# A change to a kernel

A Trainium2 kernel in raw Bass. Each change is traced through the code before it is run; then its result is given, and at the end why.

## The inputs

From the reference program:

~~~python
kernel_name = 'mk_adj_preln_d4_adj_r2_c5be8b'
~~~

The reference program's inputs, by name, type and shape:

~~~text
x: float32 [5000, 128]
adj: float32 [5000, 5000]
L0_gnn_h0: float32 [5000, 128]
L0_gnn_y: float32 [5000, 16]
L1_gnn_gcn_w: float32 [128, 128]
L1_gnn_gcn_b: float32 [128]
L1_gnn_ln_g: float32 [128]
L1_gnn_ln_b: float32 [128]
L1_gnn_w_in: float32 [128, 512]
L1_gnn_conv_w: float32 [256, 4]
L1_gnn_conv_b: float32 [256]
L1_gnn_w_xp: float32 [256, 40]
L1_gnn_w_dt: float32 [8, 256]
L1_gnn_b_dt: float32 [256]
L1_gnn_A_log: float32 [256, 16]
L1_gnn_D_skip: float32 [256]
L1_gnn_w_out: float32 [256, 128]
L2_gnn_weight: float32 [128, 128]
L2_gnn_bias: float32 [128]
L3_gnn_W: float32 [128, 128]
L3_gnn_B: float32 [128]
~~~

## The kernel

This version passes the check below. Parts that the changes do not touch are left out, as marked.

~~~python
from contextlib import ExitStack
import concourse.bass as bass
from concourse import mybir
FP32, BF16, FP16 = mybir.dt.float32, mybir.dt.bfloat16, mybir.dt.float16
FP8, U32, I32 = mybir.dt.float8e4, mybir.dt.uint32, mybir.dt.int32
ALU, ACT, AX = mybir.AluOpType, mybir.ActivationFunctionType, mybir.AxisListType
N = 5000
P = 128
D = 128
CLS = 16
T = -(-N // P)
NP = T * P
W = 512
NB = NP // W
BT = W // P
# ... lines 16 to 19 left out
HS = 4096.0
# ... lines 21 to 29 left out
TINY = 1e-30
MAXNORM = 1.0 - 1e-5
ATANH_MAX = 6.10303382275888
DATA = ["x", "adj", "L0_gnn_h0", "L0_gnn_y"]
def chain(eng, sem):
    count = [0]
    def link(ins):
        count[0] += 1
        ins.then_inc(sem, 1)
        eng.wait_ge(sem, count[0])
    return link
ROOT_SCALE = 2.0 ** 36
class Memory:
    def __init__(self, nc, ctx):
        def sb(name, shape, dt):
            return ctx.enter_context(nc.sbuf_tensor(name, shape, dt))
        self.x = sb("x_cur", [P, T, D], FP32)
        self.agg = sb("agg", [P, T, D], FP32)
        self.hh = sb("h_halves", [P, T, HP], FP16)
        self.rows = sb("row_sum", [P, T], FP32)
# ... lines 50 to 55 left out
        self.acc = [ctx.enter_context(nc.psum_tensor(f"ps{k}", [P, 2, W], FP32)) for k in range(4)]
        self.adj8 = nc.dram_tensor("adj_compact", (NB, P, T * W // 2), BF16, kind="Internal").ap()
        self.b_rows = nc.dram_tensor("b_rows", (2, ST * W), FP32, kind="Internal").ap()
def setup(nc, m, a):
    with ExitStack() as ctx:
        sem = lambda name: ctx.enter_context(nc.semaphore(name))
# ... lines 62 to 64 left out
        block = ctx.enter_context(nc.Block())
        @block.sync
        def _(sp):
            sp.dma_start(m.x[:, :, :], a["x"].rearrange("p (t d) -> p t d", d=D)).then_inc(x_in, 16)
            sp.dma_start(yt[:, :], a["L0_gnn_y"]).then_inc(y_in, 16)
            sp.wait_ge(x_in, 16)
        @block.gpsimd
        def _(pool):
            pool.memset(m.ident[:, :], 0.0).then_inc(zeroed, 1)
            pool.wait_ge(zeroed, 1)
            pool.affine_select(out=m.ident[:, :], in_=m.ident[:, :], compare_op=ALU.not_equal, fill=1.0,
                               base=0, pattern=[[-1, P]], channel_multiplier=1).then_inc(made, 1)
            pool.wait_ge(made, 1)
        @block.vector
        def _(dve):
            dve.memset(m.ones[:, :], 1.0)
            dve.memset(m.hh[:, :, 2 * D:HP], 1.0)
            dve.wait_ge(y_in, 16)
            dve.scalar_tensor_tensor(out=junk[:, :], in0=yt[:, :], scalar=1.0, in1=yt[:, :],
                                     op0=ALU.is_equal, op1=ALU.not_equal, accum_out=m.ybad[:, :]).then_inc(bad, 1)
            dve.wait_ge(bad, 1)
def rsqrt_newton(dve, link, out, y0, v, tmp, floor_scale):
    link(dve.tensor_tensor(tmp, y0, y0, ALU.mult))
    link(dve.tensor_tensor(tmp, tmp, v, ALU.mult))
    link(dve.tensor_scalar(tmp, tmp, -0.5 * floor_scale, 1.5 * floor_scale, ALU.mult, ALU.add))
    link(dve.tensor_tensor(out, tmp, y0, ALU.mult))
GT = T // 5
def layernorm(nc, ctx, m, tag, halves):
    sem = lambda name: ctx.enter_context(nc.semaphore(f"{name}_{tag}"))
    small = lambda name, *shape: ctx.enter_context(nc.sbuf_tensor(f"{name}_{tag}", [P, T, *shape], FP32))
    stats, mv = small("stats", 6), small("mv", 2)
    var, lnv, y0, tmp, rstd, shift = (small(s) for s in ("var", "lnv", "y0", "tmp", "rstd", "shift"))
    step, ln_done, var_ready, y0_ready, shift_ready, h_ready, high_ready, halves_ready = (
        sem(s) for s in ("step", "ln_done", "var_ready", "y0_ready", "shift_ready", "h_ready", "high_ready", "halves_ready"))
    def on_vector(dve):
        for t in range(T):
            last = dve.bn_stats(stats[:, t, :], m.x[:, t, :])
        link = chain(dve, step)
        link(last)
        for t in range(T):
            last = dve.bn_aggr(mv[:, t, :], stats[:, t, :])
        link(last)
        dve.tensor_scalar(var[:, :], mv[:, :, 1], LN_EPS, None, ALU.add).then_inc(var_ready, 1)
        dve.wait_ge(y0_ready, 1)
        rsqrt_newton(dve, link, rstd[:, :], y0[:, :], var[:, :], tmp[:, :], HS)
        dve.scalar_tensor_tensor(out=shift[:, :], in0=mv[:, :, 0], scalar=-1.0, in1=rstd[:, :],
                                 op0=ALU.mult, op1=ALU.mult).then_inc(shift_ready, 1)
        if halves:
            for g in range(T // GT):
                at = slice(g * GT, (g + 1) * GT)
                dve.wait_ge(h_ready, g + 1)
                dve.tensor_copy(m.hh[:, at, 0:D], m.agg[:, at, :]).then_inc(high_ready, 1)
                dve.wait_ge(high_ready, g + 1)
# ... lines 118 to 124 stand in the diff
        act.activation(y0[:, :], lnv[:, :], ACT.Exp, scale=-0.5).then_inc(y0_ready, 1)
        act.wait_ge(shift_ready, 1)
        for g in range(T // GT):
# ... lines 128 to 134 stand in the diff
        block = ctx.enter_context(nc.Block())
        @block.vector
        def _(dve):
            on_vector(dve)
        @block.scalar
        def _(act):
            on_scalar(act)
def aggregate_masked(nc, m, a):
    KC = CH * W
    NPAIR = T // 2
    with ExitStack() as ctx:
        sem = lambda name: ctx.enter_context(nc.semaphore(name))
        sb = lambda name, shape, dt: ctx.enter_context(nc.sbuf_tensor(name, shape, dt))
        adj = sb("adj32", [P, RING, KC], FP32)
        bits = sb("bits", [P, RING, KC], FP8)
        masked = sb("masked", [P, 4, 2, W], BF16)
# ... lines 151 to 154 left out
        yb = sb("y_block", [CLS, W], BF16)
# ... lines 156 to 162 left out
        norm_on_vector, norm_on_scalar, halves_ready = layernorm(nc, ctx, m, "l0", halves=True)
        chunks_of = a["adj"]
        block = ctx.enter_context(nc.Block())
        @block.sync
        def _(sp):
            sp.dma_start(yt[:, :], a["L0_gnn_y"]).then_inc(y_in, 16)
            with sp.Fori(0, NB) as ib:
                for k in range(NCH):
                    sp.wait_ge(counted, ib * NCH + k + 1)
                    sp.wait_ge(bits_ready, ib * NCH + k + 1)
                    sp.dma_start(adj[:, k % RING, :],
                                 chunks_of[bass.ds(ib, 1), :, k * KC:(k + 1) * KC].rearrange("b p n -> (b p) n")
                                 ).then_inc(adj_in[k % RING], 16)
                sp.wait_ge(x_step, ib * 4 + 4)
                sp.dma_start(h0[:, :, :], a["L0_gnn_h0"].rearrange("p (b t d) -> b p t d", t=BT, d=D)[bass.ds(ib, 1)]
                             .rearrange("b p t d -> (b p) t d")).then_inc(h0_in, 16)
        @block.scalar
        def _(act):
            act.sem_inc(counted, RING)
            act.wait_ge(y_in, 16)
            act.activation(y16[:, :], yt[:, :], ACT.Copy).then_inc(y16_ready, 1)
            norm_on_scalar(act)
            act.wait_ge(y16_ready, 1)
            with act.Fori(0, NB) as ib:
                act.wait_ge(pair_ready, ib * NPAIR + 1)
                act.activation(yb[:, :], y16[:, bass.ds(ib * W, W)], ACT.Copy).then_inc(yb_ready, 1)
# ... lines 189 to 197 left out
                for b in range(2):
                    act.activation(low[:, b, :, :], m.acc[b][:, :, D:2 * D], ACT.Copy).then_inc(low_ready, 1)
        @block.vector
        def _(dve):
# ... lines 202 to 207 left out
            with dve.Fori(0, NB) as ib:
                for k in range(NCH):
# ... lines 210 to 216 left out
                    for j in range(CH // 2):
# ... lines 218 to 221 left out
                        dve.tensor_tensor(masked[:, q % 4, :, :],
                                          bits[:, r, j * 2 * W:(j + 1) * 2 * W].rearrange("p (s n) -> p s n", s=2),
                                          m.acc[2 + q % 2][:, :, :], ALU.mult).then_inc(pair_masked, 1)
# ... lines 225 to 235 left out
                dve.tensor_scalar(inv[:, :], inv[:, :], 0.9 / HS, None, ALU.mult).then_inc(r_step, 1)
        @block.tensor
        def _(pe):
# ... lines 239 to 246 left out
            def gather(ib, q):
# ... lines 248 to 250 left out
                if 2 * q % GT == 0:
                    pe.wait_ge(halves_ready, 2 * q // GT + 1)
# ... lines 253 to 266 left out
        def _(pool):
            pool.sem_inc(x_step, 4)
            pool.wait_ge(halves_ready, T // GT)
            with pool.Fori(0, NB) as ib:
                at = bass.ds(ib * BT, BT)
# ... lines 272 to 286 left out
def aggregate_compact(nc, m, counting, tag):
    width = HW if counting else 2 * D
    KQ = QT * W
    with ExitStack() as ctx:
        sem = lambda name: ctx.enter_context(nc.semaphore(f"{name}_{tag}"))
# ... lines 292 to 295 left out
        if counting:
            norm_on_vector, norm_on_scalar, halves_ready = layernorm(nc, ctx, m, tag, halves=True)
        else:
            sb = lambda name, *shape: ctx.enter_context(nc.sbuf_tensor(f"tail_{name}", [P, *shape], FP32))
            s_blk, relu, squares = sb("s_blk", BT, D), sb("relu", BT, D), sb("squares", 2, BT, D)
            norm2, lnv, y0, tmp, rs, norm = (sb(n, 2, BT) for n in ("norm2", "lnv", "y0", "tmp", "rs", "norm"))
            arg, coef = sb("arg", BT), sb("coef", BT)
# ... lines 303 to 305 left out
        block = ctx.enter_context(nc.Block())
# ... lines 307 to 319 left out
        def tail_on_vector(dve, ib):
            TAIL = 11
            count = [0]
            def link(ins):
                count[0] += 1
                ins.then_inc(tail_step, 1)
                dve.wait_ge(tail_step, ib * TAIL + count[0])
# ... lines 327 to 340 left out
            rows = m.x[:, bass.ds(ib * BT, BT), :]
            dve.tensor_tensor(rows, rows, relu[:, :, :], ALU.add).then_inc(x_ready, 1)
        @block.sync
        def _(sp):
            with sp.Fori(0, NB) as ib:
                for k in range(4):
                    sp.wait_ge(bits_used, ib * 4 + (k + 1))
                    sp.dma_start(bits[:, k, :].bitcast(BF16),
                                 m.adj8[bass.ds(ib, 1), :, k * KQ // 2:(k + 1) * KQ // 2].rearrange("b p n -> (b p) n")
                                 ).then_inc(bits_in[k], 16)
# ... lines 351 to 370 left out
        def _(act):
            if counting:
                norm_on_scalar(act)
            with act.Fori(0, NB // 2) as pair:
                for par in range(2):
                    ib = pair * 2 + par
                    act.wait_ge(bits_used, ib * 4 + 8)
                    act.wait_ge(acc_free, ib + 1)
                    for b in range(2):
                        act.activation(low[:, 2 * par + b, :, :], m.acc[2 * par + b][:, :, D:2 * D], ACT.Copy).then_inc(low_ready, 1)
                    if not counting:
                        tail_on_scalar(act, ib)
        @block.vector
        def _(dve):
# ... lines 385 to 389 left out
            with dve.Fori(0, NB // 2) as pair:
                for par in range(2):
                    ib = pair * 2 + par
                    for b in range(2):
                        dve.wait_ge(low_ready, ib * 2 + (b + 1))
                        to = m.agg[:, bass.ds(ib * BT + 2 * b, 2), :] if counting else s_blk[:, 2 * b:2 * b + 2, :]
# ... lines 396 to 402 left out
def after_l0(nc, m, a, tag):
    with ExitStack() as ctx:
        sem = lambda name: ctx.enter_context(nc.semaphore(name))
# ... lines 406 to 408 left out
        block = ctx.enter_context(nc.Block())
        @block.sync
        def _(sp):
            sp.dma_start(h0[:, :, :], a["L0_gnn_h0"].rearrange("p (t d) -> p t d", d=D)).then_inc(h0_in, 16)
        @block.vector
        def _(dve):
            link = chain(dve, step)
            link(dve.tensor_scalar(r[:, :], m.rows[:, :], L1_FLOOR, None, ALU.max))
            link(dve.reciprocal(r[:, :], r[:, :]))
            link(dve.tensor_scalar(r[:, :], r[:, :], 0.9 / HS, None, ALU.mult))
            link(dve.tensor_tensor(m.agg[:, :, :], m.agg[:, :, :], r[:, :].unsqueeze(2).to_broadcast([P, T, D]), ALU.mult))
            link(dve.tensor_tensor(m.x[:, :, :], m.x[:, :, :], m.agg[:, :, :], ALU.add))
            dve.wait_ge(h0_in, 16)
            link(dve.scalar_tensor_tensor(out=m.x[:, :, :], in0=h0[:, :, :], scalar=0.1, in1=m.x[:, :, :],
                                          op0=ALU.mult, op1=ALU.add))
RG = 8
PE_LAG = 3
def mamba(nc, m, a, agg_scale, tag):
    with ExitStack() as ctx:
        def sem(name):
            return ctx.enter_context(nc.semaphore(f"{name}_{tag}"))
        def sb(name, shape, dt=FP32):
            return ctx.enter_context(nc.sbuf_tensor(f"{name}_{tag}", shape, dt))
# ... lines 432 to 441 left out
        var, lnv, y0, tmp, rstd, shift = (sb(s, [P, BT]) for s in ("var", "lnv", "y0", "tmp", "rstd", "shift"))
# ... lines 443 to 452 left out
        a_ready, bx_ready, c_ready, scan_done = sem("a_ready"), sem("bx_ready"), sem("c_ready"), sem("scan_done")
# ... lines 454 to 459 left out
        block = ctx.enter_context(nc.Block())
# ... lines 461 to 494 left out
        def _(pool):
            pool.sem_inc(bx_ready, 8)
            pool.memset(pick[:, :], 0.0).then_inc(pick0, 1)
            rows = pick[:, :].rearrange("k (n p) -> k n p", p=P)
# ... lines 499 to 526 left out
        def _(act):
# ... lines 528 to 620 left out
            def body(c, q, front, back):
                for u in range(UN):
# ... lines 623 to 625 left out
                    act.activation(da[:, u % RG, :], dts[:, q, u // ST, :], ACT.Exp,
                                   scale=decay[:, u:u + 1]).then_inc(a_ready, 1)
# ... lines 628 to 633 left out
        def _(dve):
# ... lines 635 to 649 left out
            def save_states(c, g):
                dve.wait_ge(scan_done, c * UN + (4 * g + 12))
                at = 4 * g % RG
# ... lines 653 to 666 left out
            def add_out(c):
                dve.wait_ge(out_full, c + 1)
                at = m.x[:, c * BT:(c + 1) * BT, :] if isinstance(c, int) else m.x[:, bass.ds(c * BT, BT), :]
# ... lines 670 to 706 left out
            def convolve(f, h, part):
                n = 8 * f + 4 * h
                if part == 0:
# ... lines 710 to 712 left out
                    dve.tensor_scalar(cv[:, h, :], xc[:, h, 0:W], conv_w[:, TAPS * h:TAPS * h + 1], conv_b[:, h:h + 1],
                                      ALU.mult, ALU.add).then_inc(conv_step, 1)
                for k in ((1,), (2, 3))[part]:
                    dve.wait_ge(conv_step, n + k)
                    dve.scalar_tensor_tensor(out=cv[:, h, :], in0=xc[:, h, k:k + W],
                                             scalar=conv_w[:, TAPS * h + k:TAPS * h + k + 1], in1=cv[:, h, :],
                                             op0=ALU.mult, op1=ALU.add).then_inc(conv_step, 1)
            def c_minus_first(f, q):
                dve.wait_ge(c_step, 3 * f + 1)
                dve.tensor_tensor(bc[32:64, :], bc[32:64, :], c_parts[32:64, q, :], ALU.subtract)
                dve.tensor_tensor(bc[64:96, :], bc[64:96, :], c_parts[64:96, q, :], ALU.subtract).then_inc(c_sub, 1)
            def c_minus_second(f, q):
                dve.wait_ge(c_step, 3 * f + 2)
                dve.tensor_tensor(bc[64:96, :], bc[64:96, :], c_parts[64:96, q, :], ALU.subtract).then_inc(c_sub, 1)
# ... lines 727 to 760 left out
        def _(pe):
# ... lines 762 to 799 left out
            def spread_c(c, q, u):
# ... lines 801 to 804 left out
                pe.matmul(c_bank[u // 2 % 2][:, u % 2, :], pick[:, n * P:(n + 1) * P], c_parts[:, q, :],
                          start=True, stop=True).then_inc(c_ready, 1)
# ... lines 807 to 820 left out
            def body(c, q, front, back):
                for u in range(UN):
# ... lines 823 to 825 left out
                    elif back:
                        add_state(c - 1, UN + u - PE_LAG)
                    if back and u == 9:
                        output(c - 1)
                    if front:
                        front_step(c + 1, 1 - q, u)
            for u in range(UN):
                front_step(0, 0, u)
            chunks(pe, body)
            for u in range(UN - PE_LAG, UN):
                add_state(NB - 1, u)
            output(NB - 1)
def hyperbolic_in(nc, m, a, tag):
# ... lines 839 to 859 stand in the diff
            sp.dma_start(bias[:, :], a["L2_gnn_bias"]).then_inc(w_in_, 16)
        @block.tensor
# ... lines 862 to 867 stand in the diff
                    mm = pe.transpose(m.acc[0][:, ib % 2, t * P:(t + 1) * P], m.agg[:, ib * BT + t, :], m.ident[:, :])
                mm.then_inc(t_full, 1)
            transposes(0)
            for ib in range(NB):
                r = ib % 2
                if ib + 1 < NB:
# ... lines 874 to 946 stand in the diff
                ts(S("poly"), S("sq"), 1 / 15, ALU.mult, 1 / 13, ALU.add)
                for k in (11, 9, 7, 5, 3, 1):
                    tt(S("poly"), S("poly"), S("sq"), ALU.mult)
                    ts(S("poly"), S("poly"), 1 / k, ALU.add)
                tt(S("poly"), S("poly"), n, ALU.mult)
                tt(S("poly"), S("poly"), out, ALU.subtract)
# ... lines 953 to 1012 stand in the diff
        sem = lambda name: ctx.enter_context(nc.semaphore(f"{name}_{tag}"))
        v2, r2, lnv, y0, tmp, rs_v, n_v, rs_r, n_r, th = (sb(n) for n in ("v2", "r2", "lnv", "y0", "tmp", "rsv", "nv", "rsr", "nr", "th"))
        big = ctx.enter_context(nc.sbuf_tensor(f"o_big_{tag}", [P, T, D], FP32))
        step, for_act, for_dve = sem("step"), sem("for_act"), sem("for_dve")
        block = ctx.enter_context(nc.Block())
        @block.scalar
        def _(act):
            act.activation(big[:, :, :], m.agg[:, :, :], ACT.Square, scale=scale).then_inc(for_dve, 1)
            act.wait_ge(for_act, 1)
            act.activation(m.agg[:, :, :], m.agg[:, :, :], ACT.Relu, scale=scale).then_inc(for_dve, 1)
            act.wait_ge(for_dve, 2)
            act.activation(big[:, :, :], m.agg[:, :, :], ACT.Square).then_inc(for_dve, 1)
            for k, v in enumerate((v2, r2)):
                act.wait_ge(for_act, 2 + k)
                act.activation(lnv[:, :], v[:, :], ACT.Ln, scale=ROOT_SCALE).then_inc(for_dve, 1)
                act.wait_ge(for_dve, 4 + 2 * k)
                act.activation(y0[:, :], lnv[:, :], ACT.Exp, scale=-0.5).then_inc(for_dve, 1)
            act.wait_ge(for_act, 4)
            act.activation(th[:, :], n_r[:, :], ACT.Tanh).then_inc(for_dve, 1)
        @block.vector
        def _(dve):
            link = chain(dve, step)
            dve.wait_ge(for_dve, 1)
            dve.reduce_sum(v2[:, :], big[:, :, :], axis=AX.X).then_inc(for_act, 1)
            dve.wait_ge(for_dve, 3)
            link(dve.reduce_sum(r2[:, :], big[:, :, :], axis=AX.X))
            for k, (v, rs, n) in enumerate(((v2, rs_v, n_v), (r2, rs_r, n_r))):
                dve.tensor_scalar(v[:, :], v[:, :], TINY, None, ALU.max).then_inc(for_act, 1)
                dve.wait_ge(for_dve, 5 + 2 * k)
                link(dve.tensor_scalar(y0[:, :], y0[:, :], ROOT_SCALE ** 0.5, None, ALU.mult))
                rsqrt_newton(dve, link, rs[:, :], y0[:, :], v[:, :], tmp[:, :], 1.0)
                link(dve.tensor_tensor(n[:, :], v[:, :], rs[:, :], ALU.mult))
            link(dve.tensor_scalar(rs_v[:, :], rs_v[:, :], ATANH_MAX, 1.0, ALU.mult, ALU.min))
            dve.tensor_tensor(n_r[:, :], n_r[:, :], rs_v[:, :], ALU.mult).then_inc(for_act, 1)
            dve.wait_ge(for_dve, 8)
            link(dve.tensor_scalar(th[:, :], th[:, :], MAXNORM, None, ALU.min))
            link(dve.tensor_tensor(th[:, :], th[:, :], rs_r[:, :], ALU.mult))
            link(dve.tensor_tensor(m.agg[:, :, :], m.agg[:, :, :], th[:, :].unsqueeze(2).to_broadcast([P, T, D]), ALU.mult))
            link(dve.tensor_tensor(m.x[:, :, :], m.x[:, :, :], m.agg[:, :, :], ALU.add))
def judge(nc, m):
    with ExitStack() as ctx:
        sb = lambda name, shape: ctx.enter_context(nc.sbuf_tensor(name, shape, FP32))
        sem = lambda name: ctx.enter_context(nc.semaphore(name))
        n1, n0, tot, odd = sb("n_one", [P, NB]), sb("n_nonzero", [P, NB]), sb("tot_row", [1, NB + 1]), sb("odd", [1, 1])
        step, diff_ready, summed = sem("j_step"), sem("diff_ready"), sem("summed")
        block = ctx.enter_context(nc.Block())
        @block.vector
        def _(dve):
            link = chain(dve, step)
            link(dve.reduce_sum(n0[:, :], m.nz[:, :].rearrange("p (b k) -> p b k", k=NCH), axis=AX.X))
            link(dve.reduce_sum(n1[:, :], m.cnt1[:, :].rearrange("p (b k) -> p b k", k=BT), axis=AX.X))
            dve.tensor_tensor(n0[:, :], n0[:, :], n1[:, :], ALU.subtract).then_inc(diff_ready, 1)
            dve.wait_ge(summed, 1)
            link(dve.tensor_copy(tot[:, :], m.acc[0][0:1, 0, 0:NB + 1]))
            link(dve.reduce_sum(odd[:, :], tot[:, :], axis=AX.X))
            link(dve.tensor_scalar(odd[:, :], odd[:, :], 0.5, None, ALU.is_gt))
            link(dve.tensor_copy(m.flag[:, :], odd[:, :]))
        @block.tensor
        def _(pe):
            pe.wait_ge(diff_ready, 1)
            pe.matmul(m.acc[0][0:1, 0, 0:NB], m.ones[:, :], n0[:, :], start=True, stop=True)
            pe.matmul(m.acc[0][0:1, 0, NB:NB + 1], m.ones[0:CLS, :], m.ybad[:, :], start=True, stop=True).then_inc(summed, 1)
# ... lines 1075 to 1077 left out
        block = ctx.enter_context(nc.Block())
        @block.sync
        def _(sp):
            sp.dma_start(out.rearrange("p (t d) -> p t d", d=D), m.x[:, :, :]).then_inc(stored, 16)
            sp.wait_ge(stored, 16)
MASKED, PLAIN, SENSITIVE = "masked", "plain", "sensitive"
def aggregate_any(nc, m, a, mode, tag):
    KC = CH * W
    with ExitStack() as ctx:
        sem = lambda name: ctx.enter_context(nc.semaphore(f"{name}_{tag}"))
        sb = lambda name, shape: ctx.enter_context(nc.sbuf_tensor(f"{name}_{tag}", shape, FP32))
# ... lines 1089 to 1101 left out
        block = ctx.enter_context(nc.Block())
        @block.sync
        def _(sp):
            if mode == MASKED:
                sp.dma_start(yt[:, :], a["L0_gnn_y"]).then_inc(y_in, 16)
            with sp.Fori(0, NB) as ib:
                for k in range(NCH):
                    sp.wait_ge(wts_used if mode == PLAIN else adj_used, ib * NCH + (k + 1))
                    sp.dma_start(adj[:, k % 2, :], a["adj"][bass.ds(ib, 1), :, k * KC:(k + 1) * KC]
                                 .rearrange("b p n -> (b p) n")).then_inc(adj_in[k % 2], 16)
        @block.tensor
        def _(pe):
            pe.sem_inc(wts_used, 2)
            pe.wait_ge(src_ready, 1)
            with pe.Fori(0, NB) as ib:
                pe.wait_ge(acc_free, ib + 1)
                for k in range(NCH):
# ... lines 1119 to 1131 left out
                    for j in range(CH):
                        for it in range(BT):
                            at = j * W + it * P
# ... lines 1135 to 1144 left out
        def _(act):
            act.activation(src[:, :, :], m.agg[:, :, :], ACT.Copy).then_inc(src_ready, 1)
# ... lines 1147 to 1151 left out
            if mode == SENSITIVE:
                with act.Fori(0, NB) as ib:
                    for k in range(NCH):
# ... lines 1155 to 1157 left out
                        act.activation(inv[:, :], inv[:, :], ACT.Exp, scale=-2.0).then_inc(exp_ready, 1)
        @block.vector
        def _(dve):
# ... lines 1161 to 1167 left out
            with dve.Fori(0, NB) as ib:
                if mode == MASKED:
                    dve.memset(abs_sum[:, :], 0.0).then_inc(abs_step, 1)
                for k in range(NCH) if mode != PLAIN else ():
                    dve.wait_ge(adj_in[k % 2], (ib * (NCH // 2) + (k // 2 + 1)) * 16)
                    dve.wait_ge(wts_used, ib * NCH + (k + 1))
                    if mode == MASKED:
                        for j in range(CH // 2):
                            dve.wait_ge(labels_ready, ib * (T // 2) + (k * CH // 2 + j + 2))
                            at = slice(2 * j * W, 2 * (j + 1) * W)
                            dve.tensor_tensor(wts[:, k % 2, at].rearrange("p (s n) -> p s n", s=2),
                                              adj[:, k % 2, at].rearrange("p (s n) -> p s n", s=2),
                                              m.acc[2 + j][:, :, :], ALU.mult).then_inc(labels_used, 1)
# ... lines 1181 to 1184 left out
                        for j in range(CH):
# ... lines 1186 to 1191 left out
                            dve.tensor_tensor(abs_sum[:, :], abs_sum[:, :], magnitude[:, :], ALU.add).then_inc(abs_step, 1)
                    else:
# ... lines 1194 to 1196 left out
                        dve.tensor_tensor(wts[:, k % 2, :], wts[:, k % 2, :], adj[:, k % 2, :], ALU.add).then_inc(sens_step, 1)
# ... lines 1198 to 1200 left out
                        dve.tensor_scalar(inv[:, :], inv[:, :], -1.0, None, ALU.add).then_inc(inv_ready, 1)
# ... lines 1202 to 1214 left out
def message(nc, m, a):
    with ExitStack() as ctx:
        sem = lambda name: ctx.enter_context(nc.semaphore(name))
        sb = lambda name, shape: ctx.enter_context(nc.sbuf_tensor(name, shape, FP32))
        w3, b3 = sb("l3_w", [P, D]), sb("l3_b", [P, D])
        blk, blk_t = sb("l3_blk", [P, BT * D]), sb("l3_blk_t", [P, W])
        w3_in, blk_ready, t_full, t_free, mx_full, mx_free = (
            sem("w3_in"), sem("l3_blk_ready"), sem("l3_t_full"), sem("l3_t_free"), sem("l3_mx_full"), sem("l3_mx_free"))
        block = ctx.enter_context(nc.Block())
        @block.sync
        def _(sp):
            sp.dma_start(w3[:, :], a["L3_gnn_W"]).then_inc(w3_in, 16)
            sp.dma_start(b3[:, :], a["L3_gnn_B"]).then_inc(w3_in, 16)
        @block.scalar
        def _(act):
            with act.Fori(0, NB) as ib:
                act.wait_ge(mx_free, ib + 1)
                act.activation(blk[:, :], m.agg[:, bass.ds(ib * BT, BT), :], ACT.Copy, scale=1.0 / HS).then_inc(blk_ready, 1)
                act.wait_ge(t_full, ib + 1)
                act.activation(blk_t[:, :], m.acc[0][:, 0, :], ACT.Copy).then_inc(t_free, 1)
        @block.tensor
        def _(pe):
            pe.wait_ge(w3_in, 32)
            with pe.Fori(0, NB) as ib:
                pe.wait_ge(blk_ready, ib + 1)
                for t in range(BT):
                    mm = pe.transpose(m.acc[0][:, 0, t * P:(t + 1) * P], blk[:, t * D:(t + 1) * D], m.ident[:, :])
                mm.then_inc(t_full, 1)
                pe.wait_ge(t_free, ib + 1)
                for t in range(BT):
                    mm = pe.matmul(m.acc[1][:, 0, t * P:(t + 1) * P], blk_t[:, t * P:(t + 1) * P], w3[:, :], start=True, stop=True)
                mm.then_inc(mx_full, 1)
        @block.vector
        def _(dve):
            dve.sem_inc(mx_free, 1)
            dve.wait_ge(w3_in, 32)
            with dve.Fori(0, NB) as ib:
                dve.wait_ge(mx_full, ib + 1)
                dve.tensor_tensor(m.agg[:, bass.ds(ib * BT, BT), :], m.acc[1][:, 0, :].rearrange("p (t d) -> p t d", d=D),
                                  b3[:, :].unsqueeze(1).to_broadcast([P, BT, D]), ALU.add).then_inc(mx_free, 1)
def add_agg(nc, m):
    with ExitStack() as ctx:
        added = ctx.enter_context(nc.semaphore("added"))
        block = ctx.enter_context(nc.Block())
        @block.vector
        def _(dve):
            dve.tensor_tensor(m.x[:, :, :], m.x[:, :, :], m.agg[:, :, :], ALU.add).then_inc(added, 1)
            dve.wait_ge(added, 1)
def clear_semaphores(nc):
    used = sorted(nc.released_uncleared_semaphores)
    block = nc.Block()
    with block:
        @block.gpsimd
        def _(pool):
            pool.sem_clear(range(used[0], used[-1] + 1))
        @block.scalar
        def _(act):
            act.nop()
        @block.tensor
        def _(pe):
            pe.nop()
        @block.vector
        def _(dve):
            dve.nop()
        @block.sync
        def _(sp):
            sp.nop()
def reload_x(nc, m, a):
    with ExitStack() as ctx:
        x_again = ctx.enter_context(nc.semaphore("x_again"))
        block = ctx.enter_context(nc.Block())
        @block.sync
        def _(sp):
            sp.dma_start(m.x[:, :, :], a["x"].rearrange("p (t d) -> p t d", d=D)).then_inc(x_again, 16)
            sp.wait_ge(x_again, 16)
def binary_path(nc, m, a):
    setup(nc, m, a)
# ... lines 1292 to 1298 stand in the diff
    clear_semaphores(nc)
    reload_x(nc, m, a)
    layernorm_phase(nc, m, "g0")
    aggregate_any(nc, m, a, MASKED, "g0")
    after_l0(nc, m, a, "any")
# ... lines 1304 to 1310 stand in the diff
    layernorm_phase(nc, m, "g3")
    message(nc, m, a)
    aggregate_any(nc, m, a, SENSITIVE, "g3")
    add_agg(nc, m)
def program(nc, a, out):
    with ExitStack() as ctx:
        m = Memory(nc, ctx)
        binary_path(nc, m, a)
        judge(nc, m)
        store_x(nc, m, out, "fast")
        other = nc.values_load(m.flag[0:1, 0:1], min_val=0, max_val=1)
        with nc.If(other > 0):
            general_path(nc, m, a)
            store_x(nc, m, out, "any")
def laid_out(x):
    import numpy as np
    rows = np.zeros((NP, x.shape[1]), x.dtype)
    rows[:N] = x
    return np.ascontiguousarray(rows.reshape(T, P, x.shape[1]).transpose(1, 0, 2).reshape(P, -1))
def halves(v):
# ... lines 1331 to 1335 left out
def kernel(**inputs):
# ... lines 1337 to 1342 left out
    adj = np.ascontiguousarray(adj.reshape(NB, W, T, P).transpose(0, 3, 2, 1).reshape(NB, P, T * W))
# ... lines 1344 to 1347 left out
    arrays = {
# ... lines 1349 to 1351 left out
        "L1_gnn_w_in": g["L1_gnn_w_in"], "L1_gnn_conv_w": halves(g["L1_gnn_conv_w"]), "L1_gnn_conv_b": halves(g["L1_gnn_conv_b"]),
        "w_cb": halves(np.concatenate([c_cols, b_cols] * 3, axis=1)), "w_r": halves(dt_cols),
        "L1_gnn_w_dt": g["L1_gnn_w_dt"], "L1_gnn_b_dt": halves(g["L1_gnn_b_dt"]), "L1_gnn_A_log": halves(g["L1_gnn_A_log"]),
# ... lines 1355 to 1364 left out
~~~

## The check

Each version is built for the chip and then run in the instruction-level simulator with its race detector on. The run must end, and the outputs must be finite and agree with the reference within bounds. A version can fail by a data race, a semaphore race, a deadlock, NaN or inf, wrong values, a read of memory that it has not written, or a refusal by the build. The simulator fills memory that was never written with NaN and refuses most reads of bytes that still belong to an earlier tile. The race detector takes semaphore waits and drains, with what follows from them, as order. Queue order serves between TensorE's matmuls and transposes, except in the row-tile case below; on another engine it does not order a compute instruction's write after an earlier compute instruction's read, whatever the distance. It also counts as data races, when nothing orders them, two engines on one PSUM bank and 32-partition quadrant, reads included; two matmuls from different row tiles of one tiling mode into one bank and quadrant; and two Pool instructions in which different Q7 cores both read or both write the same 16 partitions, the cores being counted from each operand's start partition. A wait on an engine's compute instruction covers its earlier compute instructions. Most reads of SBUF or PSUM bytes last written under another tensor's name are refused, padding included.

## Change 1, to the kernel above

~~~diff
--- before.py
+++ after.py
@@ -118,7 +118,7 @@
                 dve.tensor_tensor(m.hh[:, at, D:2 * D], m.agg[:, at, :], m.hh[:, at, 0:D],
                                   ALU.subtract).then_inc(halves_ready, 1)
             dve.wait_ge(halves_ready, T // GT)
-    def on_scalar(act):
+    def on_scalar(act, after_group=None):
         act.wait_ge(var_ready, 1)
         act.activation(lnv[:, :], var[:, :], ACT.Ln).then_inc(ln_done, 1)
         act.wait_ge(ln_done, 1)
@@ -128,7 +128,9 @@
             for t in range(g * GT, (g + 1) * GT):
                 last = act.activation(m.agg[:, t, :], m.x[:, t, :], ACT.Relu, scale=rstd[:, t:t + 1], bias=shift[:, t:t + 1])
             last.then_inc(h_ready, 1)
-    return on_vector, on_scalar, halves_ready
+            if after_group:
+                after_group(g)
+    return on_vector, on_scalar, (halves_ready if halves else h_ready)
 def layernorm_phase(nc, m, tag):
     with ExitStack() as ctx:
         on_vector, on_scalar, _ = layernorm(nc, ctx, m, tag, halves=False)
@@ -839,21 +841,29 @@
     with ExitStack() as ctx:
         sem = lambda name: ctx.enter_context(nc.semaphore(f"{name}_{tag}"))
         sb = lambda name, shape: ctx.enter_context(nc.sbuf_tensor(f"{name}_{tag}", shape, FP32))
-        names = ("xn2", "mn2", "dot", "hn2", "lnv", "y0", "tmp", "rs_x", "n_x", "rs_m", "n_m", "at_x", "at_h", "rs_h",
-                 "n_h", "lp", "lm", "sq", "poly", "mask", "arg", "th", "alpha", "x2", "xy", "num_a", "num_b", "den", "c1", "c2", "coef")
+        names = ("at_x", "at_h", "lp", "lm", "sq", "poly", "mask", "alpha", "x2", "xy", "num_a", "num_b", "den", "c1", "c2",
+                 "hn2", "cross", "h_y0", "h_tmp", "rs_h", "n_h")
         s = {n: sb(f"l2_{n}", [P, T]) for n in names}
-        big = sb("l2_big", [P, T, D])
-        w_t, bias = sb("l2_w", [P, D]), sb("l2_bias", [P, D])
-        b_sq = sb("l2_bsq", [P, D])
-        b1 = {n: sb(f"l2b_{n}", [P, 1]) for n in ("n2", "lnv", "y0", "tmp", "rs", "n", "th", "beta", "y2")}
-        blk_t = sb("l2_blk_t", [P, 2, W])
+        norm2, lnv, y0, tmp, rs, norm = (sb(f"l2_{n}", [P, 2 * T + 1]) for n in ("norm2", "lnv", "y0", "tmp", "rs", "norm"))
+        OF_X, OF_M, OF_B = slice(0, T), slice(T, 2 * T), slice(2 * T, 2 * T + 1)
+        dot, arg, th = sb("l2_dot", [P, T]), sb("l2_arg", [P, T + 1]), sb("l2_th", [P, T + 1])
+        beta, y2 = sb("l2_beta", [P, 1]), sb("l2_y2", [P, 1])
+        mx, bias_part = sb("l2_mx", [P, T, D]), sb("l2_bias_part", [P, T, D])
+        w_t, bias, b_sq = sb("l2_w", [P, D]), sb("l2_bias", [P, D]), sb("l2_bsq", [P, D])
+        blk_t, h_sq, mx_sq, mx_b = sb("l2_blk_t", [P, 2, W]), sb("l2_h_sq", [P, 2, BT, D]), sb("l2_mx_sq", [P, 2, BT, D]), sb("l2_mx_b", [P, 2, BT, D])
         w_in_, step, for_act, for_dve = sem("l2_w_in"), sem("l2_step"), sem("l2_for_act"), sem("l2_for_dve")
-        t_full, t_free, mx_full, mx_free = sem("t_full"), sem("t_free"), sem("mx_full"), sem("mx_free")
+        t_full, t_free, mx_full, mx_copied = sem("t_full"), sem("t_free"), sem("mx_full"), sem("mx_copied")
+        h_sq_ready, mx_sq_ready, mx_b_ready, reduced = sem("h_sq_ready"), sem("mx_sq_ready"), sem("mx_b_ready"), sem("reduced")
+        c_ready, bias_part_ready, sum_step, high_ready, halves_ready = (
+            sem("c_ready"), sem("bias_part_ready"), sem("sum_step"), sem("high_ready"), sem("halves_ready"))
+        norm_on_vector, norm_on_scalar, h_ready = layernorm(nc, ctx, m, f"hyper_{tag}", halves=False)
         block = ctx.enter_context(nc.Block())
         S = lambda n: s[n][:, :]
-        B = lambda n: b1[n][:, :]
-        wide = lambda ap: ap.unsqueeze(2).to_broadcast([P, T, D])
-        bias_w = bias[:, :].unsqueeze(1).to_broadcast([P, T, D])
+        rows = lambda ib: slice(ib * BT, (ib + 1) * BT)
+        by_tile = lambda ap: ap.rearrange("p (t d) -> p t d", d=D)
+        bias_on = lambda n: bias[:, :].unsqueeze(1).to_broadcast([P, n, D])
+        HAS = BT * NB // GT
+        PER = NB // HAS
         @block.sync
         def _(sp):
             sp.dma_start(w_t[:, :], a["L2_gnn_weight"]).then_inc(w_in_, 16)
@@ -862,6 +872,7 @@
         def _(pe):
             pe.wait_ge(w_in_, 32)
             def transposes(ib):
+                pe.wait_ge(h_ready, ib // PER + 1)
                 if ib >= 2:
                     pe.wait_ge(t_free, ib - 1)
                 for t in range(BT):
@@ -874,73 +885,80 @@
                     transposes(ib + 1)
                 pe.wait_ge(t_free, ib + 1)
                 if ib >= 2:
-                    pe.wait_ge(mx_free, ib - 1)
+                    pe.wait_ge(mx_copied, ib - 1)
+                    pe.wait_ge(mx_sq_ready, ib - 1)
                 for t in range(BT):
                     mm = pe.matmul(m.acc[1][:, r, t * P:(t + 1) * P], blk_t[:, r, t * P:(t + 1) * P], w_t[:, :], start=True, stop=True)
                 mm.then_inc(mx_full, 1)
+        @block.gpsimd
+        def _(pool):
+            def squares(ib):
+                pool.wait_ge(h_ready, ib // PER + 1)
+                if ib >= 2:
+                    pool.wait_ge(reduced, 3 * (ib - 2) + 1)
+                pool.tensor_tensor(h_sq[:, ib % 2, :, :], m.agg[:, rows(ib), :], m.agg[:, rows(ib), :], ALU.mult).then_inc(h_sq_ready, 1)
+            pool.wait_ge(w_in_, 32)
+            squares(0)
+            for ib in range(NB):
+                if ib + 1 < NB:
+                    squares(ib + 1)
+                pool.wait_ge(mx_copied, ib + 1)
+                if ib >= 2:
+                    pool.wait_ge(reduced, 3 * (ib - 2) + 3)
+                pool.tensor_tensor(mx_b[:, ib % 2, :, :], mx[:, rows(ib), :], bias_on(BT), ALU.mult).then_inc(mx_b_ready, 1)
+            pool.wait_ge(c_ready, 1)
+            for g in range(T // GT):
+                at = slice(g * GT, (g + 1) * GT)
+                pool.tensor_tensor(bias_part[:, at, :], bias_on(GT), s["c2"][:, at].unsqueeze(2).to_broadcast([P, GT, D]),
+                                   ALU.mult).then_inc(bias_part_ready, 1)
         @block.scalar
         def _(act):
-            act.activation(big[:, :, :], m.agg[:, :, :], ACT.Square, scale=1.0 / HS).then_inc(for_dve, 1)
-            for ib in range(NB):
-                act.wait_ge(t_full, ib + 1)
-                if ib >= 2:
-                    act.wait_ge(mx_full, ib - 1)
-                act.activation(blk_t[:, ib % 2, :], m.acc[0][:, ib % 2, :], ACT.Copy, scale=1.0 / HS).then_inc(t_free, 1)
-            turn = [0]
-            def take(n=1):
-                turn[0] += n
-                act.wait_ge(for_act, turn[0])
-            done = [1]
-            def give(ins):
-                done[0] += 1
+            def products(g):
+                for ib in range(g * PER, (g + 1) * PER):
+                    act.wait_ge(t_full, ib + 1)
+                    if ib >= 2:
+                        act.wait_ge(mx_full, ib - 1)
+                    act.activation(blk_t[:, ib % 2, :], m.acc[0][:, ib % 2, :], ACT.Copy, scale=1.0 / HS).then_inc(t_free, 1)
+                for ib in range(g * PER, (g + 1) * PER):
+                    act.wait_ge(mx_full, ib + 1)
+                    if ib >= 2:
+                        act.wait_ge(reduced, 3 * (ib - 2) + 2)
+                    act.activation(mx_sq[:, ib % 2, :, :], by_tile(m.acc[1][:, ib % 2, :]), ACT.Square).then_inc(mx_sq_ready, 1)
+            norm_on_scalar(act, lambda g: products(g - 1) if g else None)
+            products(HAS - 1)
+            def give(ins, n):
                 ins.then_inc(for_dve, 1)
-                act.wait_ge(for_dve, done[0])
-            take()
-            act.wait_ge(mx_free, NB)
-            give(act.activation(big[:, :, :], m.agg[:, :, :], ACT.Square))
-            for v, lnv, y0 in ((S("xn2"), S("lnv"), S("y0")), (S("mn2"), S("lnv"), S("y0")), (B("n2"), B("lnv"), B("y0"))):
-                take()
-                give(act.activation(lnv, v, ACT.Ln, scale=ROOT_SCALE))
-                give(act.activation(y0, lnv, ACT.Exp, scale=-0.5))
-            take()
-            give(act.activation(S("lp"), S("n_x"), ACT.Ln, bias=1.0))
-            give(act.activation(S("lm"), S("n_x"), ACT.Ln, scale=-1.0, bias=1.0))
-            take()
-            give(act.activation(S("th"), S("arg"), ACT.Tanh))
-            give(act.activation(B("th"), B("n"), ACT.Tanh))
-            take()
-            give(act.activation(big[:, :, :], m.agg[:, :, :], ACT.Square))
-            take()
-            give(act.activation(S("lnv"), S("hn2"), ACT.Ln, scale=ROOT_SCALE))
-            give(act.activation(S("y0"), S("lnv"), ACT.Exp, scale=-0.5))
-            take()
-            give(act.activation(S("lp"), S("n_h"), ACT.Ln, bias=1.0))
-            give(act.activation(S("lm"), S("n_h"), ACT.Ln, scale=-1.0, bias=1.0))
-            take()
-            give(act.activation(m.hh[:, :, 0:D], m.agg[:, :, :], ACT.Copy))
+                act.wait_ge(for_dve, n)
+            act.wait_ge(for_act, 1)
+            give(act.activation(lnv[:, :], norm2[:, :], ACT.Ln, scale=ROOT_SCALE), 1)
+            give(act.activation(y0[:, :], lnv[:, :], ACT.Exp, scale=-0.5), 2)
+            act.wait_ge(for_act, 2)
+            give(act.activation(S("lp"), norm[:, OF_X], ACT.Ln, bias=1.0), 3)
+            give(act.activation(S("lm"), norm[:, OF_X], ACT.Ln, scale=-1.0, bias=1.0), 4)
+            act.wait_ge(for_act, 3)
+            give(act.activation(th[:, :], arg[:, :], ACT.Tanh), 5)
+            act.wait_ge(for_act, 4)
+            give(act.activation(S("lp"), S("hn2"), ACT.Ln, scale=ROOT_SCALE), 6)
+            give(act.activation(S("h_y0"), S("lp"), ACT.Exp, scale=-0.5), 7)
+            act.wait_ge(for_act, 5)
+            give(act.activation(S("lp"), S("n_h"), ACT.Ln, bias=1.0), 8)
+            give(act.activation(S("lm"), S("n_h"), ACT.Ln, scale=-1.0, bias=1.0), 9)
+            for g in range(T // GT):
+                at = slice(g * GT, (g + 1) * GT)
+                act.wait_ge(sum_step, 2 * g + 2)
+                act.activation(m.hh[:, at, 0:D], m.agg[:, at, :], ACT.Copy).then_inc(high_ready, 1)
         @block.vector
         def _(dve):
+            norm_on_vector(dve)
             link = chain(dve, step)
-            got = [0]
-            def hand(ins):
-                got[0] += 1
+            def tt(out, x, y, op):
+                link(dve.tensor_tensor(out, x, y, op))
+            def ts(out, x, s1, op0, s2=None, op1=ALU.bypass):
+                link(dve.tensor_scalar(out, x, s1, s2, op0, op1) if s2 is not None else dve.tensor_scalar(out, x, s1, None, op0))
+            def hand(ins, n):
                 ins.then_inc(for_act, 1)
-                dve.wait_ge(for_act, got[0])
-            back = [0]
-            def take(n=1):
-                back[0] += n
-                dve.wait_ge(for_dve, back[0])
-            tt = lambda out, x, y, op: link(dve.tensor_tensor(out, x, y, op))
-            ts = lambda out, x, s1, op0, s2=None, op1=ALU.bypass: link(dve.tensor_scalar(out, x, s1, s2, op0, op1)
-                                                                      if s2 is not None else dve.tensor_scalar(out, x, s1, None, op0))
-            def root(v, y0, tmp, rs, n):
-                hand(dve.tensor_scalar(v, v, TINY, None, ALU.max))
-                take(2)
-                ts(y0, y0, ROOT_SCALE ** 0.5, ALU.mult)
-                rsqrt_newton(dve, link, rs, y0, v, tmp, 1.0)
-                tt(n, v, rs, ALU.mult)
+                dve.wait_ge(for_act, n)
             def artanh(n, out):
-                take(2)
                 tt(out, S("lp"), S("lm"), ALU.subtract)
                 ts(out, out, 0.5, ALU.mult)
                 tt(S("sq"), n, n, ALU.mult)
@@ -953,60 +971,91 @@
                 ts(S("mask"), n, 0.25, ALU.is_lt)
                 tt(S("poly"), S("poly"), S("mask"), ALU.mult)
                 tt(out, out, S("poly"), ALU.add)
-            take()
+            def reduce(ib):
+                to = slice(T + ib * BT, T + (ib + 1) * BT)
+                dve.wait_ge(h_sq_ready, ib + 1)
+                dve.reduce_sum(norm2[:, rows(ib)], h_sq[:, ib % 2, :, :], axis=AX.X).then_inc(reduced, 1)
+                dve.wait_ge(mx_sq_ready, ib + 1)
+                dve.reduce_sum(norm2[:, to], mx_sq[:, ib % 2, :, :], axis=AX.X).then_inc(reduced, 1)
+                dve.wait_ge(mx_b_ready, ib + 1)
+                dve.reduce_sum(dot[:, rows(ib)], mx_b[:, ib % 2, :, :], axis=AX.X).then_inc(reduced, 1)
+            dve.wait_ge(w_in_, 32)
+            tt(b_sq[:, :], bias[:, :], bias[:, :], ALU.mult)
+            link(dve.reduce_sum(norm2[:, OF_B], b_sq[:, :], axis=AX.X))
             for ib in range(NB):
                 dve.wait_ge(mx_full, ib + 1)
-                dve.tensor_copy(m.agg[:, ib * BT:(ib + 1) * BT, :],
-                                m.acc[1][:, ib % 2, :].rearrange("p (t d) -> p t d", d=D)).then_inc(mx_free, 1)
-            hand(dve.reduce_sum(S("xn2"), big[:, :, :], axis=AX.X))
-            dve.wait_ge(w_in_, 32)
-            take()
-            link(dve.reduce_sum(S("mn2"), big[:, :, :], axis=AX.X))
-            tt(big[:, :, :], m.agg[:, :, :], bias_w, ALU.mult)
-            link(dve.reduce_sum(S("dot"), big[:, :, :], axis=AX.X))
-            tt(b_sq[:, :], bias[:, :], bias[:, :], ALU.mult)
-            link(dve.reduce_sum(B("n2"), b_sq[:, :], axis=AX.X))
-            root(S("xn2"), S("y0"), S("tmp"), S("rs_x"), S("n_x"))
-            root(S("mn2"), S("y0"), S("tmp"), S("rs_m"), S("n_m"))
-            root(B("n2"), B("y0"), B("tmp"), B("rs"), B("n"))
-            hand(dve.tensor_scalar(S("n_x"), S("n_x"), 1.0 - 1e-7, None, ALU.min))
-            artanh(S("n_x"), S("at_x"))
-            tt(S("arg"), S("n_m"), S("rs_x"), ALU.mult)
-            hand(dve.tensor_tensor(S("arg"), S("arg"), S("at_x"), ALU.mult))
-            take(2)
-            ts(S("alpha"), S("th"), MAXNORM, ALU.min)
-            tt(S("alpha"), S("alpha"), S("rs_m"), ALU.mult)
-            ts(B("beta"), B("th"), MAXNORM, ALU.min)
-            tt(B("beta"), B("beta"), B("rs"), ALU.mult)
-            tt(B("y2"), B("beta"), B("beta"), ALU.mult)
-            tt(B("y2"), B("y2"), B("n2"), ALU.mult)
+                dve.tensor_copy(mx[:, rows(ib), :], by_tile(m.acc[1][:, ib % 2, :])).then_inc(mx_copied, 1)
+                if ib:
+                    reduce(ib - 1)
+            reduce(NB - 1)
+            dve.wait_ge(reduced, 3 * NB)
+            ts(norm2[:, OF_X], norm2[:, OF_X], 1.0 / HS ** 2, ALU.mult)
+            hand(dve.tensor_scalar(norm2[:, :], norm2[:, :], TINY, None, ALU.max), 1)
+            dve.wait_ge(for_dve, 2)
+            ts(y0[:, :], y0[:, :], ROOT_SCALE ** 0.5, ALU.mult)
+            rsqrt_newton(dve, link, rs[:, :], y0[:, :], norm2[:, :], tmp[:, :], 1.0)
+            tt(norm[:, :], norm2[:, :], rs[:, :], ALU.mult)
+            hand(dve.tensor_scalar(norm[:, OF_X], norm[:, OF_X], 1.0 - 1e-7, None, ALU.min), 2)
+            dve.wait_ge(for_dve, 4)
+            artanh(norm[:, OF_X], S("at_x"))
+            tt(arg[:, OF_X], norm[:, OF_M], rs[:, OF_X], ALU.mult)
+            tt(arg[:, OF_X], arg[:, OF_X], S("at_x"), ALU.mult)
+            hand(dve.tensor_copy(arg[:, T:T + 1], norm[:, OF_B]), 3)
+            dve.wait_ge(for_dve, 5)
+            ts(th[:, :], th[:, :], MAXNORM, ALU.min)
+            tt(S("alpha"), th[:, OF_X], rs[:, OF_M], ALU.mult)
+            tt(beta[:, :], th[:, T:T + 1], rs[:, OF_B], ALU.mult)
+            tt(y2[:, :], beta[:, :], beta[:, :], ALU.mult)
+            tt(y2[:, :], y2[:, :], norm2[:, OF_B], ALU.mult)
             tt(S("x2"), S("alpha"), S("alpha"), ALU.mult)
-            tt(S("x2"), S("x2"), S("mn2"), ALU.mult)
-            tt(S("xy"), S("alpha"), S("dot"), ALU.mult)
-            ts(S("xy"), S("xy"), B("beta"), ALU.mult, 2.0, ALU.mult)
-            ts(S("num_a"), S("xy"), B("y2"), ALU.add, 1.0, ALU.add)
+            tt(S("x2"), S("x2"), norm2[:, OF_M], ALU.mult)
+            tt(S("xy"), S("alpha"), dot[:, :], ALU.mult)
+            ts(S("xy"), S("xy"), beta[:, :], ALU.mult, 2.0, ALU.mult)
+            ts(S("num_a"), S("xy"), y2[:, :], ALU.add, 1.0, ALU.add)
             ts(S("num_b"), S("x2"), -1.0, ALU.mult, 1.0, ALU.add)
-            ts(S("den"), S("x2"), B("y2"), ALU.mult, 1.0, ALU.add)
+            ts(S("den"), S("x2"), y2[:, :], ALU.mult, 1.0, ALU.add)
             tt(S("den"), S("den"), S("xy"), ALU.add)
             ts(S("den"), S("den"), 1e-15, ALU.max)
             link(dve.reciprocal(S("den"), S("den")))
             tt(S("c1"), S("num_a"), S("alpha"), ALU.mult)
             tt(S("c1"), S("c1"), S("den"), ALU.mult)
-            ts(S("c2"), S("num_b"), B("beta"), ALU.mult)
+            ts(S("c2"), S("num_b"), beta[:, :], ALU.mult)
             tt(S("c2"), S("c2"), S("den"), ALU.mult)
-            tt(m.agg[:, :, :], m.agg[:, :, :], wide(S("c1")), ALU.mult)
-            tt(big[:, :, :], bias_w, wide(S("c2")), ALU.mult)
-            hand(dve.tensor_tensor(m.agg[:, :, :], m.agg[:, :, :], big[:, :, :], ALU.add))
-            take()
-            link(dve.reduce_sum(S("hn2"), big[:, :, :], axis=AX.X))
-            root(S("hn2"), S("y0"), S("tmp"), S("rs_h"), S("n_h"))
-            hand(dve.tensor_scalar(S("n_h"), S("n_h"), MAXNORM, None, ALU.min))
+            tt(S("hn2"), S("c1"), norm2[:, OF_M], ALU.mult)
+            tt(S("cross"), S("c2"), dot[:, :], ALU.mult)
+            ts(S("cross"), S("cross"), 2.0, ALU.mult)
+            tt(S("hn2"), S("hn2"), S("cross"), ALU.add)
+            tt(S("hn2"), S("hn2"), S("c1"), ALU.mult)
+            tt(S("cross"), S("c2"), S("c2"), ALU.mult)
+            ts(S("cross"), S("cross"), norm2[:, OF_B], ALU.mult)
+            tt(S("hn2"), S("hn2"), S("cross"), ALU.add)
+            hand(dve.tensor_scalar(S("hn2"), S("hn2"), TINY, None, ALU.max), 4)
+            dve.wait_ge(for_dve, 7)
+            ts(S("h_y0"), S("h_y0"), ROOT_SCALE ** 0.5, ALU.mult)
+            rsqrt_newton(dve, link, S("rs_h"), S("h_y0"), S("hn2"), S("h_tmp"), 1.0)
+            tt(S("n_h"), S("hn2"), S("rs_h"), ALU.mult)
+            hand(dve.tensor_scalar(S("n_h"), S("n_h"), MAXNORM, None, ALU.min), 5)
+            dve.wait_ge(for_dve, 9)
             artanh(S("n_h"), S("at_h"))
-            tt(S("coef"), S("at_h"), S("rs_h"), ALU.mult)
-            ts(S("coef"), S("coef"), HS, ALU.mult)
-            hand(dve.tensor_tensor(m.agg[:, :, :], m.agg[:, :, :], wide(S("coef")), ALU.mult))
-            take()
-            link(dve.tensor_tensor(m.hh[:, :, D:2 * D], m.agg[:, :, :], m.hh[:, :, 0:D], ALU.subtract))
+            tt(S("at_h"), S("at_h"), S("rs_h"), ALU.mult)
+            ts(S("at_h"), S("at_h"), HS, ALU.mult)
+            tt(S("c2"), S("c2"), S("at_h"), ALU.mult)
+            dve.tensor_tensor(S("c1"), S("c1"), S("at_h"), ALU.mult).then_inc(c_ready, 1)
+            dve.wait_ge(c_ready, 1)
+            def low_half(g):
+                at = slice(g * GT, (g + 1) * GT)
+                dve.wait_ge(high_ready, g + 1)
+                dve.tensor_tensor(m.hh[:, at, D:2 * D], m.agg[:, at, :], m.hh[:, at, 0:D], ALU.subtract).then_inc(halves_ready, 1)
+            for g in range(T // GT):
+                at = slice(g * GT, (g + 1) * GT)
+                dve.tensor_tensor(m.agg[:, at, :], mx[:, at, :], s["c1"][:, at].unsqueeze(2).to_broadcast([P, GT, D]),
+                                  ALU.mult).then_inc(sum_step, 1)
+                dve.wait_ge(sum_step, 2 * g + 1)
+                dve.wait_ge(bias_part_ready, g + 1)
+                dve.tensor_tensor(m.agg[:, at, :], m.agg[:, at, :], bias_part[:, at, :], ALU.add).then_inc(sum_step, 1)
+                if g:
+                    low_half(g - 1)
+            low_half(T // GT - 1)
 def hyperbolic_out(nc, m, scale, tag):
     with ExitStack() as ctx:
         sb = lambda name: ctx.enter_context(nc.sbuf_tensor(f"o_{name}_{tag}", [P, T], FP32))
@@ -1292,7 +1341,6 @@
     aggregate_masked(nc, m, a)
     aggregate_compact(nc, m, True, "l1")
     mamba(nc, m, a, 1.0 / HS, "fast")
-    layernorm_phase(nc, m, "l2")
     hyperbolic_in(nc, m, a, "fast")
     aggregate_compact(nc, m, False, "l2")
 def general_path(nc, m, a):
@@ -1304,7 +1352,6 @@
     layernorm_phase(nc, m, "g1")
     aggregate_any(nc, m, a, PLAIN, "g1")
     mamba(nc, m, a, 1.0 / HS, "any")
-    layernorm_phase(nc, m, "g2")
     hyperbolic_in(nc, m, a, "any")
     aggregate_any(nc, m, a, PLAIN, "g2")
     hyperbolic_out(nc, m, 1.0 / HS, "any")
~~~

### Trace

1. Hunks in order.
- `layernorm`: `on_scalar` gains `after_group(g)`, called after each `h_ready` increment; with `halves=False` it returns `h_ready`.
- `hyperbolic_in` allocations: `norm2` and kin `[P, 2T+1]`, `mx`, `bias_part` `[P,T,D]`, two-slot `h_sq`, `mx_sq`, `mx_b`; new semaphores; `HAS`, `PER`; layernorm folded in.
- PE `transposes` waits `h_ready`.
- PE matmul waits `mx_copied` and `mx_sq_ready`; new Pool block; ScalarE `products(g)` reads `m.acc[0]` and `m.acc[1]`; ScalarE tail rewritten with fixed counts.
- VectorE: copy of `m.acc[1]` into `mx`, `reduce(ib)`, closed form for `hn2`, grouped writes of `m.agg` and `m.hh`.
- Both paths drop their `layernorm_phase` call.

2. Constants. T = 40, NP = 5120, NB = 10, BT = 4, GT = 8. `HAS = 4*10//8 = 5`, `PER = 2`. Group g normalises tiles 8g..8g+7, which are blocks 2g and 2g+1. `h_ready >= ib//2 + 1` gives 1 for ib = 0, 1, then 3 for ib = 5 and 5 for ib = 9, the last increment. The counts agree.

3. Space. `bias_part` adds 40*128*4 = 20480 bytes per partition over the old `big`. The three two-slot buffers add 3*4096 = 12288, and the layernorm smalls about 2240. The total cannot be formed, since `HP` and lines 50 to 55 are left out. The semaphore count on the general path cannot be formed either.

4. Banks. `m.acc[k]` is `[P, 2, W]` fp32, and 512*4 = 2048 bytes is one bank per slot. So `m.acc[1][:, r, :]` is one whole bank on all four quadrants.

5. ScalarE order. Relu group 0; group 1; `products(0)`; group 2; `products(1)`; group 3; `products(2)`; group 4; `products(3)`; `products(4)`. `products(0)` runs Copy blk 0 (`t_full>=1`), Copy blk 1 (`t_full>=2`), Square 0 (`mx_full>=1`), Square 1 (`mx_full>=2`).

6. Can the streams wait on each other for ever? PE runs tr(0), tr(1), then mm(0) after `t_free>=1`, tr(2) after `h_ready>=2` and `t_free>=1`, then mm(1) after `t_free>=2`. `h_ready` reaches 2 before `products(0)` starts, so Square 1 obtains `mx_full>=2`.
Next, tr(3) needs `t_free>=2`. mm(2) needs `t_free>=3`, `mx_copied>=1` and `mx_sq_ready>=1`. In `products(1)`, Copy 2 needs `mx_full>=1` and Copy 3 needs `mx_full>=2`, both met.
Square 2 needs `reduced>=2`, from `reduce(0)`, which follows copy(1) on VectorE and needs `h_sq_ready>=1` and `mx_sq_ready>=1`. Square 3 needs `mx_full>=4`, so tr(4) with `h_ready>=3` (given before `products(1)`), and `reduced>=5` from `reduce(1)`, which follows copy(2).
Pool runs sq0, sq1, mxb0 (`mx_copied>=1`), sq2 (`reduced>=1`), mxb1 (`mx_copied>=2`), sq3 (`reduced>=4`), mxb2. `reduce(0)` needs mxb0 and `reduce(1)` needs mxb1; both precede the waits that depend on them.
At the end, mm(9) needs `mx_sq_ready>=8` from `products(3)`, and `reduce(9)` brings `reduced` to 30. No cycle forms.

7. PE writes against readers of `m.acc[1]`. mm(ib) into slot r waits `mx_copied>=ib-1` and `mx_sq_ready>=ib-1`, which cover both readers of block ib-2. For `m.acc[0]`, tr(ib) waits `t_free>=ib-1`, and ScalarE is its only reader. These waits close the write side.

8. Are the two readers of one `m.acc[1]` bank ordered against each other? VectorE has `dve.wait_ge(mx_full, ib + 1)` then `dve.tensor_copy(mx[:, rows(ib), :], by_tile(m.acc[1][:, ib % 2, :]))`. ScalarE has `act.wait_ge(mx_full, ib + 1)` then `act.activation(mx_sq[...], by_tile(m.acc[1][:, ib % 2, :]), ACT.Square)`.
For ib = 0, ScalarE's earlier waits are `var_ready`, `ln_done`, `shift_ready`, `t_full>=1`, `t_full>=2` and `mx_full>=1`. `shift_ready` comes from a VectorE instruction ahead of copy(0), so it does not cover the copy. `t_full>=2` comes from tr(1), which waited only on `w_in_` and `h_ready`. None of these follows `mx_copied>=1`.
In the other direction, VectorE's waits before copy(0) are the layernorm waits, `w_in_`, `step` and `mx_full>=1`. mm(0) follows `t_free>=1`, which is Copy 0 and precedes Square 0. The first `mx_sq_ready` wait on VectorE is in `reduce(0)`, after copy(1).
So copy(0) and Square 0 read the same bank and quadrants with no order between them.

9. Do later trips differ? For ib = 1, both engines wait `mx_full>=2` and nothing links them. For ib = 2, `reduced>=2` covers copy(0) and copy(1) but not copy(2). For ib = 9, `reduced>=23` comes from `reduce(7)`, which covers copy(8) only. The pair is unordered on all ten blocks.
The Trainium skill, "PSUM — Partial Sum Buffer", states that a ScalarE read and a VectorE read on one bank and quadrant at once raise a collision error. The check counts that pair as a data race, reads included. In the old code VectorE alone read `m.acc[1]`.

10. Slot reuse in SBUF. `h_sq` slot ib%2 is rewritten after `reduced>=3(ib-2)+1`, `mx_sq` after `+2` and `mx_b` after `+3`. These match the three reductions of block ib-2, for example 7, 8 and 9 for ib = 4. `blk_t` is rewritten after `mx_full>=ib-1`. All four are covered.

11. Pool operands are all SBUF and start at partition 0, so each core stays on its own 16 partitions. `bias` is read after `w_in_>=32`. `c2` is read after `c_ready`, which is incremented by the VectorE instruction after the linked `c2` update.

12. First writes. `norm2` columns 0..39 and 40..79 come from `reduce`, and column 80 from the `b_sq` sum; all precede the wait `reduced>=30` or a link. `arg` columns 0..39 and 40 are written before `for_act` 3. `lp` is rewritten after `for_act>=4`, which follows the first `artanh`. `for_dve` waits 2, 4, 5, 7 and 9 match the `give` counts.

13. The final writes to `m.agg` follow `reduced>=30`, which covers Pool's squares through `h_sq_ready` and PE's transposes through `mx_full`. ScalarE copies group g after `sum_step>=2g+2`, and `low_half` waits `high_ready`. No wait on `halves_ready` ends the block; what block exit does about that is not printed.

14. Values. `hn2 = c1*(c1*mn2 + 2*c2*dot) + c2²*n2` is the squared norm of `c1*mx + c2*bias`. The `1/HS**2` factor replaces the old Square scale. The arithmetic matches the old form.

15. Weighing. No deadlock, unwritten read or wrong formula appears, and the space total is unknown. The unordered ScalarE and VectorE reads of `m.acc[1][:, 0, :]` at ib = 0 lie on the binary path and hold on every schedule. The version is expected to fail first by that PSUM bank conflict, reported as a data race.

Verdict before the run: it fails with a data race (chance of passing: 4 in 100).

### Result

The version failed with a data race.

~~~text
PsumBankConflict: PSUM bank conflict (core 0): Activation READ(ps1) and the earlier DVE READ(ps1) both use PSUM bank 2, partitions 0-31, and nothing orders them: the earlier instruction is DVE instruction #1764 and engine Activation is only synchronized with DVE instructions through #1761.
Prior Instruction I-6719 : DVE TensorCopy wait:S[mx_full_fast]>=1 out=[dt.float32@l2_mx_fast_set:[[5120, 128], [1, 512]]] in=[dt.float32@ps1_set:[[1024, 128], [1, 512]]]  update:S[mx_copied_fast]++1
Current Instruction I-6510 : ACT Activation wait:S[mx_full_fast]>=1 out=[dt.float32@l2_mx_sq_fast_set:[[1024, 128], [1, 512]]] in=[dt.float32@ps1_set:[[1024, 128], [1, 512]], 0, 1, 0] func=ActivationFunctionType.Square  update:S[mx_sq_ready_fast]++1
~~~

## Trying a fix

Step 8 found this: the message's earlier DVE read, #1764, is the `TensorCopy` into `l2_mx_fast`; the Activation read is `Square`, known ordered only through DVE #1761. Both wait `mx_full_fast>=1`. `Square` must wait for that copy: `mx_copied` already counts it and implies `mx_full`.

~~~diff
--- before.py
+++ after.py
@@ -921,5 +921,5 @@
                     act.activation(blk_t[:, ib % 2, :], m.acc[0][:, ib % 2, :], ACT.Copy, scale=1.0 / HS).then_inc(t_free, 1)
                 for ib in range(g * PER, (g + 1) * PER):
-                    act.wait_ge(mx_full, ib + 1)
+                    act.wait_ge(mx_copied, ib + 1)
                     if ib >= 2:
                         act.wait_ge(reduced, 3 * (ib - 2) + 2)
~~~

Square ib now follows copy(ib), and copy(ib) follows the matmuls through `mx_full`, so all ten pairs are ordered. The new risk is a cycle: copy(ib) comes after `reduce(ib - 2)`, which needs only Square ib-2 and Pool's product of block ib-2, both earlier, so none closes. No space or semaphore is added. A fault hidden behind the first one, in the rewritten tail or on the general path, remains possible. Chance of passing: 88 in 100.

The patched version passed the check.

The pass confirms that `mx_copied` orders the two reads on the simulated runs and that the new wait closes no cycle there; it was not run on a chip. This is a cure: the overlap of the copy and the Square of one block is given up. The forecast's "which needs only Square ib-2 and Pool's product of block ib-2" is false: `reduce(ib - 2)` also waits `h_sq_ready`, which Pool raises without waiting for copy(ib).

## Why change 1 failed

The rule stands in the check and in the Trainium skill, "PSUM — Partial Sum Buffer": two engines may not use one bank and quadrant at once, reads included. Before the change VectorE was the sole reader of `m.acc[1]` here; ScalarE squared `m.agg` in SBUF after `mx_free` reached `NB`. On a chip, that page reports a collision error and mostly wrong data for overlapping reads (not run on a chip for this kernel).

The trace in hindsight. Steps 8 and 9 decided it: step 8 names the pair and block that the message reports. Step 9's claim for blocks 1 to 9 holds by the code but was not run, as the message stops at block 0. Step 3 left the space and semaphore totals open; the version reached the simulator, so the build accepted both. Step 13 left open the missing final wait on `halves_ready`; the patched version keeps those lines and passes. Steps 12 and 14 are likewise consistent with the pass.

To carry over. When a change lets a second engine read the same PSUM bank and quadrant, check that waits order the two reads, directly or through a chain, or that one engine reads the SBUF copy instead; a shared wait on the matmul's semaphore orders each reader after TensorE but not after the other reader.
